# Two-layer macaron transformer with gated feed-forwards around causal multi-head attention

A Trainium2 kernel in Tile, and a series of changes to it. Each change is traced through the code, then its result is given.

The kernel keeps the activations of four 512-column chunks in SBUF and runs feed-forward f0, attention 0, feed-forwards f1 and f2, attention 1 and feed-forward f3 over them. In attention, each group of four heads of one query chunk is one `n`; `load` stacks split BF16 parts of q and k from DRAM scratch, `mx_unit` finds row maxima, `st_pair` and `exp_pair` build the exponentials, and `av_part` sums them against `va`, whose ones column yields the divisor. The list `slots` gives 160 steps; the maxima of later groups are threaded into the steps of earlier ones through `maxima`, and `load_to` runs three steps ahead. PE, Activation, DVE and Pool are listed in `tc.manual_schedule` and keep the code's order, while tile dependencies order them against each other and against the DMAs on the sync queue. Pools on the left and right sides of SBUF open and close as the stages change.

## The inputs

The reference program's inputs, by name, type and shape:

~~~text
L0_attn_x: float32 [1, 2048, 256]
L0_attn_W_qkv: float32 [256, 768]
L0_attn_W_o: float32 [256, 256]
L0_ffn_w_gate_up: float32 [2048, 256]
L0_ffn_w_proj: float32 [256, 1024]
L1_attn_Wq: float32 [256, 256]
L1_attn_bq: float32 [256]
L1_attn_Wk: float32 [256, 256]
L1_attn_bk: float32 [256]
L1_attn_Wv: float32 [256, 256]
L1_attn_bv: float32 [256]
L1_attn_Wo: float32 [256, 256]
L1_attn_bo: float32 [256]
L1_ffn_w_gate: float32 [256, 1024]
L1_ffn_w_up: float32 [256, 1024]
L1_ffn_w_down: float32 [1024, 256]
~~~

## The kernel

This version passes the check below.

~~~python
from collections import deque
from contextlib import ExitStack
import ml_dtypes
import numpy as np
import concourse.bass as bass
import concourse.tile as tile
from concourse import mybir
from concourse._compat import with_exitstack
from concourse.masks import make_identity
F32 = mybir.dt.float32
BF16 = mybir.dt.bfloat16
AF = mybir.ActivationFunctionType
ALU = mybir.AluOpType
AX = mybir.AxisListType
PSUM = bass.MemoryType.PSUM
P = 128
S = 2048
E = 256
DC = E // P
H = 16
D = E // H
SLOT = 32
G = 4
F = 1024
FC = F // P
CH = 512
NCH = S // CH
T = CH // P
MASK = -1.0e30
Q_PARTS = (0, 0, 1, 1, 0, 2)
K_PARTS = (0, 1, 0, 1, 2, 0)
TERMS = len(Q_PARTS)
RM = TERMS * D
ROWS = {0: RM + 9, 1: RM + 3}
HB = H // DC
@with_exitstack
def macaron_kernel(ctx: ExitStack, tc: tile.TileContext, a, out):
    nc = tc.nc
    cpool = ctx.enter_context(tc.tile_pool(name="const", bufs=1))
    wpool = ctx.enter_context(tc.tile_pool(name="weights", bufs=1))
    xpool = ctx.enter_context(tc.tile_pool(name="x", bufs=1))
    ps2 = ctx.enter_context(tc.tile_pool(name="ps2", bufs=2, space=PSUM))
    ps3 = ctx.enter_context(tc.tile_pool(name="ps3", bufs=3, space=PSUM))
    ps1 = ctx.enter_context(tc.tile_pool(name="ps1", bufs=1, space=PSUM))
    def ps_pair(name):
        return ps2.tile([P, 2, CH], F32, tag="pair", name=name)
    def ps_one(name):
        return ps3.tile([P, CH], F32, tag="one", name=name)
    def ps_acc(name):
        return ps1.tile([P, CH], F32, tag="acc", name=name)
    ctx.enter_context(
        tc.manual_schedule(
            engines={
                mybir.EngineType.PE,
                mybir.EngineType.Activation,
                mybir.EngineType.DVE,
                mybir.EngineType.Pool,
            }
        )
    )
    xs = [xpool.tile([P, DC, CH], F32, tag=f"x{c}", name=f"x{c}") for c in range(NCH)]
    xns = [xpool.tile([P, DC, CH], F32, tag=f"xn{c}", name=f"xn{c}") for c in range(NCH)]
    def load_x(c, engine):
        engine.dma_start(
            out=xs[c], in_=a["xT"][:, c * CH : (c + 1) * CH].rearrange("(dc p) s -> p dc s", p=P)
        )
    ident = cpool.tile([P, P], F32, name="ident")
    make_identity(nc, ident)
    ident_b = cpool.tile([P, P], BF16, name="ident_b")
    nc.vector.tensor_copy(ident_b, ident)
    mask_qk = cpool.tile([P, P], BF16, name="mask_qk")
    mask_kq = cpool.tile([P, P], BF16, name="mask_kq")
    for mask, step, row in ((mask_qk, -1, 1), (mask_kq, 1, -1)):
        nc.gpsimd.memset(mask, 0.0)
        nc.gpsimd.affine_select(
            out=mask, in_=mask, compare_op=ALU.is_ge, fill=MASK, base=0, pattern=[[step, P]],
            channel_multiplier=row,
        )
    half_m = cpool.tile([P, P], BF16, name="half_m")
    nc.vector.memset(half_m, 0.0)
    nc.vector.memset(half_m[0:64, 0:64], 1.0)
    nc.vector.memset(half_m[64:128, 64:128], 1.0)
    mean_m = cpool.tile([P, P], F32, name="mean_m")
    nc.vector.memset(mean_m, 1.0 / E)
    ones_m = cpool.tile([P, P], F32, name="ones_m")
    nc.vector.memset(ones_m, 1.0)
    eps_ln = cpool.tile([P, 1], F32, name="eps_ln")
    nc.vector.memset(eps_ln, 1e-5)
    eps_rms = cpool.tile([P, 1], F32, name="eps_rms")
    nc.vector.memset(eps_rms, 4 * float(np.finfo(np.float32).eps))
    lpool = ctx.enter_context(tc.tile_pool(name="ln", bufs=1))
    dram = ctx.enter_context(tc.tile_pool(name="scratch", bufs=1, space=bass.MemoryType.DRAM))
    ffn0_scope = ExitStack()
    w0pool = ffn0_scope.enter_context(tc.tile_pool(name="weights0", bufs=1, side="right"))
    wgu0 = w0pool.tile([P, DC, 2 * F], BF16, name="wgu0")
    wp0 = w0pool.tile([P, FC, E], BF16, name="wp0")
    raw_scope = ExitStack()
    rp = raw_scope.enter_context(tc.tile_pool(name="quant_raw", bufs=6, side="right"))
    qp = raw_scope.enter_context(tc.tile_pool(name="quant", bufs=3, side="right"))
    def quantize(i):
        if i < 4 * DC:
            n, dc = (0, 2, 1, 3)[i // DC], i % DC
            raw = rp.tile([P, 512], F32, tag="raw", name=f"raw{i}")
            nc.sync.dma_start(
                out=raw, in_=a["w_gu0"][dc * P : (dc + 1) * P, n * 512 : (n + 1) * 512]
            )
            dst = wgu0[:, dc, n * 512 : (n + 1) * 512]
        else:
            n = i - 4 * DC
            raw = rp.tile([P, 2, E], F32, tag="raw", name=f"raw{i}")
            nc.sync.dma_start(
                out=raw,
                in_=a["w_p0"][n * 2 * P : (n + 1) * 2 * P, :].rearrange("(fc p) d -> p fc d", p=P),
            )
            raw = raw.rearrange("p f d -> p (f d)")
            dst = wp0[:, 2 * n : 2 * n + 2, :].rearrange("p f d -> p (f d)")
        aw = qp.tile([P, 512], BF16, tag="aw", bufs=4, name=f"aw{i}")
        nc.scalar.activation(aw, raw, AF.Abs)
        sg = qp.tile([P, 512], BF16, tag="sg", bufs=4, name=f"sg{i}")
        nc.scalar.activation(sg, raw, AF.Sign)
        yield
        ps = ps_acc(f"psq{i}")
        nc.tensor.matmul(ps, lhsT=half_m, rhs=aw, start=True, stop=True)
        yield
        sc = qp.tile([P, 512], BF16, tag="sc", name=f"sc{i}")
        nc.vector.tensor_scalar(sc, ps, 1.0 / 64.0, 1e-8, ALU.mult, ALU.max)
        big = qp.tile([P, 512], BF16, tag="big", name=f"big{i}")
        nc.vector.scalar_tensor_tensor(big, sc, 257.0 / 512.0, aw, ALU.mult, ALU.is_lt)
        df = qp.tile([P, 512], BF16, tag="df", name=f"df{i}")
        nc.vector.tensor_tensor(df, sc, aw, ALU.subtract)
        q = qp.tile([P, 512], BF16, tag="q", name=f"q{i}")
        nc.vector.tensor_tensor(q, big, sg, ALU.mult)
        wh = qp.tile([P, 512], BF16, tag="wh", name=f"wh{i}")
        nc.vector.tensor_tensor(wh, aw, df, ALU.add)
        nc.vector.tensor_tensor(dst, wh, q, ALU.mult)
        yield
    def load_attn(layer):
        wqkv = wpool.tile([P, DC, 3 * E], F32, tag="wqkv", name=f"wqkv{layer}")
        nc.sync.dma_start(out=wqkv, in_=a[f"w_qkv{layer}"].rearrange("(dc p) f -> p dc f", p=P))
        wo = wpool.tile([P, G // 2, E], F32, tag="wo", name=f"wo{layer}")
        nc.sync.dma_start(out=wo, in_=a[f"w_o{layer}"].rearrange("(q p) d -> p q d", p=P))
        return wqkv, wo
    background = deque()
    held = deque()
    pending = [0] * NCH
    def draw(work):
        while work and next(work[0], "end") == "end":
            work.popleft()
    def pull():
        for work in list(background)[:2]:
            if next(work, "end") == "end":
                background.remove(work)
    def ready(c):
        while pending[c]:
            pull()
    def root(ps, eps, scale, name):
        tt = lpool.tile([P, CH // SLOT, SLOT], F32, tag="tt", name=f"tt_{name}")
        nc.vector.transpose(tt.rearrange("p b s -> p (b s)"), ps)
        r = lpool.tile([P, CH // SLOT], F32, tag="r", bufs=3, name=f"r_{name}")
        nc.scalar.activation(r, tt[:, :, 0], AF.Sqrt, bias=eps, scale=scale)
        return r
    def spread(r, pool, bufs, name):
        nc.vector.reciprocal(r, r)
        sd = pool.tile([P, CH], F32, tag="sd", bufs=bufs, name=f"sd_{name}")
        nc.vector.transpose(
            sd.rearrange("p (b s) -> p b s", s=SLOT),
            r.unsqueeze(2).to_broadcast([P, CH // SLOT, SLOT]),
        )
        return sd
    def high(t):
        t = t.bitcast(BF16)
        return t.rearrange(
            "p a (n two) -> p a n two" if len(t.shape) == 3 else "p (n two) -> p n two", two=2
        )[..., 1]
    def low(t):
        t = t.bitcast(BF16)
        return t.rearrange(
            "p a (n two) -> p a n two" if len(t.shape) == 3 else "p (n two) -> p n two", two=2
        )[..., 0]
    def split(c, hp, name):
        xn = xns[c]
        mid = hp.tile([P, DC, CH], F32, tag="xmid", bufs=2, name=f"xm_{name}")
        nc.vector.tensor_tensor(mid, xn, high(xn), ALU.subtract)
        nc.vector.tensor_tensor(low(xn), mid, high(mid), ALU.subtract)
        return high(xn), high(mid), low(xn)
    def layernorm(c, name):
        pending[c] += 1
        def pieces():
            x, xn = xs[c], xns[c]
            s = lpool.tile([P, CH], F32, tag="s", bufs=2, name=f"s_{name}")
            nc.gpsimd.tensor_tensor(s, x[:, 0, :], x[:, 1, :], ALU.add)
            yield
            yield
            pm = ps_one(f"pm_{name}")
            nc.tensor.matmul(pm, lhsT=mean_m, rhs=s, start=True, stop=True)
            xc = lpool.tile([P, DC, CH], F32, tag="xc", bufs=2, name=f"xc_{name}")
            nc.vector.tensor_tensor(
                xc, x, pm.unsqueeze(1).to_broadcast([P, DC, CH]), ALU.subtract
            )
            nc.scalar.activation(xn, xc, AF.Square)
            v = lpool.tile([P, CH], F32, tag="s", bufs=2, name=f"v_{name}")
            nc.gpsimd.tensor_tensor(v, xn[:, 0, :], xn[:, 1, :], ALU.add)
            yield
            yield
            pv = ps_one(f"pv_{name}")
            nc.tensor.matmul(pv, lhsT=mean_m, rhs=v, start=True, stop=True)
            r = root(pv, eps_ln, 1.0, f"ln_{name}")
            yield
            sd = spread(r, lpool, 2, f"ln_{name}")
            for dc in range(DC):
                nc.gpsimd.tensor_tensor(xn[:, dc, :], xc[:, dc, :], sd, ALU.mult)
            pending[c] -= 1
            yield
        return pieces()
    def gate_up(xn, wgu, f, name):
        pg = ps_pair(f"pg_{name}")
        for half in range(2):
            for dc in range(DC):
                nc.tensor.matmul(
                    pg[:, half, :],
                    lhsT=wgu[:, dc, half * F + f * P : half * F + (f + 1) * P],
                    rhs=xn[:, dc, :],
                    start=dc == 0,
                    stop=dc == DC - 1,
                )
        return pg
    def down(po, h, w, dc, fs):
        for f in fs:
            nc.tensor.matmul(
                po,
                lhsT=w[:, f, dc * P : (dc + 1) * P],
                rhs=h[:, f, :],
                start=f == 0,
                stop=f == FC - 1,
            )
    def gate_up0(xp, f, name):
        pg = ps_pair(f"pg_{name}")
        for half in range(2):
            for part in range(3):
                for dc in range(DC):
                    nc.tensor.matmul(
                        pg[:, half, :],
                        lhsT=wgu0[:, dc, half * F + f * P : half * F + (f + 1) * P],
                        rhs=xp[part][:, dc, :],
                        start=part == 0 and dc == 0,
                        stop=part == 2 and dc == DC - 1,
                    )
        return pg
    def member(pg, to, hp, name):
        sl = hp.tile([P, CH], F32, tag="sl", bufs=2, name=f"sl_{name}")
        nc.scalar.activation(sl, pg[:, 0, :], AF.Silu)
        nc.vector.tensor_tensor(to, sl, pg[:, 1, :], ALU.mult)
    def steps0(c, xp, h, hp, own, name):
        ss = own.tile([P, CH], F32, tag="ss", bufs=2, name=f"ss_{name}")
        mids = [hp.tile([P, 4, CH], F32, tag="hr", bufs=4, name=f"hm_{name}_{q}") for q in range(2)]
        def last_part(f):
            m = mids[f // 4][:, f % 4, :]
            nc.vector.tensor_tensor(low(h[:, f, :]), m, high(m), ALU.subtract)
        for f in range(FC):
            member(gate_up0(xp, f, f"{name}_{f}"), h[:, f, :], hp, f"{name}_{f}")
            m = mids[f // 4][:, f % 4, :]
            nc.vector.tensor_tensor(m, h[:, f, :], high(h[:, f, :]), ALU.subtract)
            if f == 0:
                nc.gpsimd.tensor_tensor(ss, h[:, f, :], h[:, f, :], ALU.mult)
            else:
                sq = own.tile([P, CH], F32, tag="sq", bufs=2, name=f"sq_{name}_{f}")
                nc.scalar.activation(sq, h[:, f, :], AF.Square)
                nc.gpsimd.tensor_tensor(ss, ss, sq, ALU.add)
                last_part(f - 1)
            yield
        last_part(FC - 1)
        parts = [
            (high(h[:, f, :]), high(mids[f // 4][:, f % 4, :]), low(h[:, f, :])) for f in range(FC)
        ]
        return ss, parts
    def tail0(c, ss, parts, hp, name):
        yield
        pss = ps_one(f"pss_{name}")
        nc.tensor.matmul(pss, lhsT=ones_m, rhs=ss, start=True, stop=True)
        r = root(pss, eps_rms, 4.0 / F, f"rms_{name}")
        yield
        inv = spread(r, hp, 1, f"rms_{name}")
        for dc in range(DC):
            po = ps_one(f"po_{name}_{dc}")
            for f in range(FC):
                for part in range(3):
                    nc.tensor.matmul(
                        po,
                        lhsT=wp0[:, f, dc * P : (dc + 1) * P],
                        rhs=parts[f][part],
                        start=f == 0 and part == 0,
                        stop=f == FC - 1 and part == 2,
                    )
            y = hp.tile([P, CH], F32, tag="y", bufs=1, name=f"y_{name}_{dc}")
            nc.vector.tensor_tensor(y, po, inv, ALU.mult)
            nc.gpsimd.tensor_tensor(xs[c][:, dc, :], y, xs[c][:, dc, :], ALU.add)
            yield
    def steps1(c, h, hp, name, sparse):
        for q in range(FC // 4):
            hr = hp.tile([P, 4, CH], F32, tag="hr", bufs=4, name=f"hr_{name}_{q}")
            for r in range(4):
                f = 4 * q + r
                member(gate_up(xns[c], w1[0], f, f"{name}_{f}"), hr[:, r, :], hp, f"{name}_{f}")
                if r == 3:
                    sparse.append(sparsify(h[:, 4 * q : 4 * q + 4, :], hr, hp, f"{name}_{q}"))
                yield
    def sparsify(h, hr, hp, name):
        ab = h
        nc.scalar.activation(ab, hr, AF.Abs)
        ge = hp.tile([P, 6, CH], BF16, tag="ge", bufs=1, name=f"ge_{name}")
        at = 0
        for m in range(3):
            n = 3 - m
            nc.vector.tensor_tensor(
                ge[:, at : at + n, :],
                ab[:, m : m + 1, :].to_broadcast([P, n, CH]),
                ab[:, m + 1 : 4, :],
                ALU.is_ge,
            )
            at += n
            if m == 0:
                yield
        ct = hp.tile([P, 4, CH], BF16, tag="ct", bufs=2, name=f"ct_{name}")
        nc.gpsimd.tensor_tensor(ct[:, 0, :], ge[:, 0, :], ge[:, 1, :], ALU.add)
        nc.gpsimd.tensor_tensor(ct[:, 0, :], ct[:, 0, :], ge[:, 2, :], ALU.add)
        nc.gpsimd.tensor_tensor(ct[:, 1, :], ge[:, 0, :], ge[:, 3, :], ALU.subtract)
        nc.gpsimd.tensor_tensor(ct[:, 1, :], ct[:, 1, :], ge[:, 4, :], ALU.subtract)
        yield
        nc.vector.tensor_tensor(ct[:, 2:4, :], ge[:, 1:3, :], ge[:, 3:5, :], ALU.add)
        nc.vector.tensor_tensor(ct[:, 2, :], ct[:, 2, :], ge[:, 5, :], ALU.subtract)
        nc.vector.tensor_tensor(ct[:, 3, :], ct[:, 3, :], ge[:, 5, :], ALU.add)
        bounds = ((2.0, ALU.is_ge), (-1.0, ALU.is_le), (0.0, ALU.is_le), (1.0, ALU.is_le))
        for r in (2, 3, 0, 1):
            bound, op = bounds[r]
            nc.vector.scalar_tensor_tensor(h[:, r, :], ct[:, r, :], bound, hr[:, r, :], op, ALU.mult)
            if r == 2:
                yield
        yield
    def tail1(c, h, name, at_end):
        pos = [ps_acc(f"po_{name}_0"), ps_one(f"po_{name}_1")]
        for fs in (range(FC // 2), range(FC // 2, FC)) if at_end else (range(FC),):
            for dc in range(DC):
                down(pos[dc], h, w1[1], dc, fs)
                if fs[-1] == FC - 1:
                    nc.vector.scalar_tensor_tensor(
                        xs[c][:, dc, :], pos[dc], 0.5, xs[c][:, dc, :], ALU.mult, ALU.add
                    )
                yield
    def feed_forwards(stages, beside, own=None):
        with tc.tile_pool(name=f"ffn_{stages[0][1]}", bufs=1) as hp:
            tail = None
            sparse = deque()
            xp = None
            own = own or hp
            for s, (kind, stage, order) in enumerate(stages):
                for at, c in enumerate(order):
                    ready(c)
                    name = f"{stage}_{c}"
                    h = hp.tile([P, FC, CH], F32, tag="h", bufs=2, name=f"h_{name}")
                    if kind == 0:
                        work = steps0(c, xp or split(c, own, name), h, hp, own, name)
                        xp = None
                    else:
                        work = steps1(c, h, hp, name, sparse)
                    for f in range(FC):
                        next(work)
                        quantize_on()
                        pull()
                        if tail and f in tail[0]:
                            next(tail[1])
                            if f == tail[0][-1]:
                                tail[2]()
                                tail = None
                        draw(sparse)
                        quantize_on()
                        if kind == 0 and f >= FC - 2 and not xp and at + 1 < NCH:
                            b = order[at + 1]
                            if not pending[b]:
                                xp = split(b, own, f"{stage}_{b}")
                        beside(s, at, f)
                    def done(c=c, s=s):
                        if s == len(stages) - 1:
                            ending(c, stages[s][1])
                        else:
                            background.append(layernorm(c, f"{stages[s + 1][1]}_{c}"))
                    if kind == 0:
                        try:
                            next(work)
                        except StopIteration as end:
                            tail = ((0, 1, 2, 3), tail0(c, *end.value, own, name), done)
                    else:
                        last = s == len(stages) - 1 and c == order[-1]
                        tail = ((4, 5), tail1(c, h, name, last), done)
            for k, _ in enumerate(tail[1]):
                while k == 1 and sparse:
                    draw(sparse)
            tail[2]()
    def attention(layer, following):
        wqkv, wo = attn_w[layer]
        VW = D + 1
        rows = ROWS[layer]
        with ExitStack() as st:
            ka = st.enter_context(tc.tile_pool(name=f"ka{layer}", bufs=1, side="right"))
            parts = {
                (w, c): dram.tile([DC, TERMS, P, CH], BF16, name=f"d{w}{layer}_{c}")
                for w in "kq"
                for c in range(NCH)
            }
            def values(pool, c):
                return pool.tile(
                    [P, T, H * VW + SLOT - VW], F32, tag=f"va{c}", name=f"va{layer}_{c}"
                )
            va = [values(ka, 0)]
            done = set()
            turns = {}
            def prep_qk(c, what):
                ready(c)
                if what == "k" and c > 0:
                    nc.gpsimd.memset(va[c], 1.0)
                at = 0 if what == "q" else DC
                name = f"{layer}_{what}{c}"
                dn = ka.tile([P, DC, CH], F32, tag="dn", bufs=2 - layer, name=f"dn{name}")
                pt = [
                    ka.tile([P, DC, CH], BF16, tag=f"part{j}", bufs=1, name=f"p{j}{name}")
                    for j in range(3)
                ]
                for i in range(DC):
                    pp = ps_one(f"pp{name}_{i}")
                    for dc in range(DC):
                        nc.tensor.matmul(
                            pp,
                            lhsT=wqkv[:, dc, (at + i) * P : (at + i + 1) * P],
                            rhs=xns[c][:, dc, :],
                            start=dc == 0,
                            stop=dc == DC - 1,
                        )
                    if layer == 0:
                        nc.scalar.copy(pt[0][:, i, :], pp)
                        nc.vector.tensor_tensor(dn[:, i, :], pp, pt[0][:, i, :], ALU.subtract)
                    else:
                        nc.scalar.activation(
                            dn[:, i, :], pp, AF.Identity, bias=b_qk[:, at + i : at + i + 1]
                        )
                    if i == 0:
                        yield
                if layer == 1:
                    sw = ka.tile([P, DC, CH], F32, tag="sw", bufs=1, name=f"sw_{what}{c}")
                    for o in range(2):
                        nc.sync.dma_start(
                            out=sw[o * 64 : o * 64 + 64, :, :],
                            in_=dn[64 - o * 64 : 128 - o * 64, :, :],
                        )
                    if turns.get("of") != c:
                        turns["of"] = c
                        turns["cs"] = ka.tile(
                            [P, 2, CH], F32, tag="cs", bufs=1, name=f"cs_{what}{c}"
                        )
                        nc.sync.dma_start(
                            out=turns["cs"], in_=a["cos_sin"][:, :, c * CH : (c + 1) * CH]
                        )
                    cs = turns["cs"]
                    yield
                    yield
                    nc.vector.tensor_tensor(
                        dn, dn, cs[:, 0:1, :].to_broadcast([P, DC, CH]), ALU.mult
                    )
                    for i in range(DC):
                        nc.gpsimd.tensor_tensor(sw[:, i, :], sw[:, i, :], cs[:, 1, :], ALU.mult)
                    yield
                    nc.vector.tensor_tensor(dn, dn, sw, ALU.add)
                    nc.scalar.copy(pt[0], dn)
                    nc.vector.tensor_tensor(dn, dn, pt[0], ALU.subtract)
                nc.scalar.copy(pt[1], dn)
                nc.gpsimd.tensor_tensor(pt[2], dn, pt[1], ALU.subtract)
                for j in range(3):
                    for m, part in enumerate(Q_PARTS if what == "q" else K_PARTS):
                        if part == j:
                            nc.sync.dma_start(
                                out=parts[what, c][:, m, :, :].rearrange("i p t -> p i t"),
                                in_=pt[j],
                            )
                done.add((what, c))
                yield
            def prep_v(c):
                ready(c)
                for t in range(0, T, 2):
                    pp = ps_one(f"pv{layer}_{c}_{t}").rearrange("p (t f) -> p t f", t=2)
                    for i in range(2):
                        for dc in range(DC):
                            nc.tensor.matmul(
                                pp[:, i, :],
                                lhsT=xns[c][:, dc, (t + i) * P : (t + i + 1) * P],
                                rhs=wqkv[:, dc, 2 * E : 3 * E],
                                start=dc == 0,
                                stop=dc == DC - 1,
                            )
                    for i in range(2):
                        vs = va[c][:, t + i, 0 : H * VW].rearrange("p (h d) -> p h d", d=VW)[:, :, 0:D]
                        pv = pp[:, i, :].rearrange("p (h d) -> p h d", d=D)
                        if layer == 0:
                            nc.scalar.copy(vs, pv)
                        else:
                            nc.vector.tensor_tensor(
                                vs, pv, b_v.rearrange("p (h d) -> p h d", d=D), ALU.add
                            )
                    if t + 2 == T:
                        done.add(("v", c))
                    yield
            def first():
                nc.gpsimd.memset(va[0], 1.0)
                yield
                for work in (prep_qk(0, "k"), prep_qk(0, "q"), prep_v(0)):
                    yield from work
            yield first()
            kv = st.enter_context(tc.tile_pool(name=f"kv{layer}", bufs=1))
            ap = st.enter_context(tc.tile_pool(name=f"at{layer}", bufs=2))
            va += [values(kv, c) for c in range(1, NCH)]
            acc = ps_acc(f"pav{layer}")
            zts = {}
            zs = {}
            qs = {}
            ks = {}
            def load(n, kc):
                c, g = divmod(n, G)
                def stack(to, what, of, extra):
                    nc.sync.dma_start(
                        out=to[0:RM],
                        in_=parts[what, of][g // 2]
                        .rearrange("m (d u) t -> (m d) u t", u=HB)[:, g % 2 * 4 : g % 2 * 4 + 4, :],
                    )
                    nc.sync.dma_start(out=to[RM:rows], in_=extra[0 : rows - RM])
                need("k", kc)
                ks[n, kc] = kv.tile(
                    [P, 4, CH], BF16, tag="kd" if kc == c else "ko", bufs=4 if kc == c else 5,
                    name=f"k{layer}_{n}_{kc}",
                )
                stack(ks[n, kc], "k", kc, a["k_rows"][c - kc])
                if n not in qs:
                    need("q", c)
                    qs[n] = kv.tile([P, 4, CH], BF16, tag="q", bufs=4, name=f"q{layer}_{n}")
                    stack(qs[n], "q", c, a["q_rows"][g])
            mxs = {}
            negs = {}
            turned_max = set()
            def mx_unit(n, t, kc, heads):
                c, g = divmod(n, G)
                if n not in mxs:
                    mxs[n] = ap.tile([P, T, 4, NCH], F32, tag="mx", bufs=4, name=f"mx{layer}_{n}")
                w = (t + 1) * P if kc == c else CH
                for hh in heads:
                    pq = ps_one(f"pq{layer}_{n}_{t}_{kc}_{hh}")[:, 0:w]
                    nc.tensor.matmul(
                        pq,
                        lhsT=qs[n][0:rows, hh, t * P : (t + 1) * P],
                        rhs=ks[n, kc][0:rows, hh, 0:w],
                        start=True,
                        stop=kc < c,
                    )
                    if kc == c:
                        nc.tensor.matmul(
                            pq[:, w - P : w], lhsT=ident_b, rhs=mask_qk, start=False, stop=True
                        )
                    nc.vector.tensor_reduce(mxs[n][:, t, hh, kc : kc + 1], pq, AX.X, ALU.max)
            def mx_end(n):
                c = n // G
                ng = ap.tile([P, T, 3, 4], F32, tag="neg", name=f"neg{layer}_{n}")
                nc.vector.tensor_reduce(
                    ng[:, :, 0, :], mxs.pop(n)[:, :, :, 0 : c + 1], AX.X, ALU.max, negate=True
                )
                top = ng.bitcast(BF16).rearrange("p t m (h two) -> p t m h two", two=2)[..., 1]
                for m in range(2):
                    nc.vector.tensor_tensor(
                        ng[:, :, m + 1, :], ng[:, :, m, :], top[:, :, m, :], ALU.subtract
                    )
                negs[n] = top
            def mx_turn(n):
                pt = ps_one(f"ptm{layer}_{n}")[0:12, :]
                top = negs.pop(n)
                for t in range(T):
                    nc.tensor.matmul(
                        pt[:, t * P : (t + 1) * P],
                        lhsT=top[:, t, :, :].rearrange("p m h -> p (m h)"),
                        rhs=ident_b,
                        start=True,
                        stop=True,
                    )
                qx = ap.tile([12, CH], BF16, tag="qx", bufs=2, name=f"qx{layer}_{n}")
                nc.scalar.copy(qx, pt)
                for m in range(3):
                    nc.sync.dma_start(out=qs[n][RM + m : RM + m + 1, :, :], in_=qx[4 * m : 4 * m + 4, :])
                turned_max.add(n)
            def banks(name, apart):
                if not apart:
                    pair = ps_pair(name)
                    return pair, [pair[:, i, :] for i in range(2)]
                return None, [ps_one(f"{name}_{i}") for i in range(2)]
            def st_pair(n, kb, hp, apart=False):
                c, g = divmod(n, G)
                kc, t = divmod(kb, T)
                lo = t * P if kc == c else 0
                pair, ps = banks(f"pst{layer}_{n}_{kb}_{hp}", apart)
                for i in range(2):
                    hh = 2 * hp + i
                    nc.tensor.matmul(
                        ps[i][:, lo:CH],
                        lhsT=ks[n, kc][0:rows, hh, t * P : (t + 1) * P],
                        rhs=qs[n][0:rows, hh, lo:CH],
                        start=True,
                        stop=kc < c,
                    )
                    if kc == c:
                        nc.tensor.matmul(
                            ps[i][:, lo : lo + P], lhsT=ident_b, rhs=mask_kq, start=False, stop=True
                        )
                return pair, ps
            def exp_pair(n, kb, hp, scores):
                pair, ps = scores
                c, g = divmod(n, G)
                kc, t = divmod(kb, T)
                lo = t * P if kc == c else 0
                pT = ap.tile([P, 2, CH], F32, tag="pT", bufs=5, name=f"pT{layer}_{n}_{kb}_{hp}")
                if pair is not None:
                    nc.scalar.activation(pT[:, :, lo:CH], pair[:, :, lo:CH], AF.Exp, scale=0.25)
                else:
                    for i in range(2):
                        nc.scalar.activation(pT[:, i, lo:CH], ps[i][:, lo:CH], AF.Exp, scale=0.25)
                return pT
            def av_part(n, kb, pTs, part):
                c, g = divmod(n, G)
                kc, t = divmod(kb, T)
                lo = t * P if kc == c else 0
                mid = (lo + CH) // 2 if CH - lo > CH // 2 else CH
                a, b = ((lo, mid), (mid, CH))[part]
                if a < b:
                    for hh in range(4):
                        v0 = (4 * g + hh) * VW
                        nc.tensor.matmul(
                            acc[hh * SLOT : (hh + 1) * SLOT, a:b],
                            lhsT=va[kc][:, t, v0 : v0 + SLOT],
                            rhs=pTs[hh // 2][:, hh % 2, a:b],
                            start=kb == 0 and part == 0,
                            stop=kb == (c + 1) * T - 1,
                            skip_group_check=True,
                        )
                if part == 0 and kc == c:
                    divide(n, t)
            def divide(n, t):
                c, g = divmod(n, G)
                q, r = divmod(g, 2)
                if (c, q) not in zts:
                    zts[c, q] = ap.tile(
                        [P, CH // SLOT, SLOT], F32, tag="zt", name=f"zt{layer}_{c}_{q}"
                    )
                yt = ap.tile([P, P // SLOT, SLOT], F32, tag="yt", bufs=3, name=f"yt{layer}_{n}_{t}")
                nc.vector.transpose(
                    yt.rearrange("p b s -> p (b s)"), acc[:, t * P : (t + 1) * P]
                )
                rd = ap.tile([P, P // SLOT], F32, tag="rd", bufs=3, name=f"rd{layer}_{n}_{t}")
                nc.vector.reciprocal(rd, yt[:, :, D])
                nc.gpsimd.tensor_tensor(
                    zts[c, q][:, t * T : (t + 1) * T, r * D : (r + 1) * D],
                    yt[:, :, 0:D],
                    rd.unsqueeze(2).to_broadcast([P, P // SLOT, D]),
                    ALU.mult,
                )
            def turn_back(c, q):
                if q == 0:
                    zs[c] = ap.tile([P, G // 2, CH], F32, tag="z", bufs=1, name=f"z{layer}_{c}")
                nc.vector.transpose(zs[c][:, q, :], zts.pop((c, q)).rearrange("p b s -> p (b s)"))
            def output(c, dc):
                po = ps_one(f"pwo{layer}_{c}_{dc}")
                for q in range(G // 2):
                    nc.tensor.matmul(
                        po,
                        lhsT=wo[:, q, dc * P : (dc + 1) * P],
                        rhs=zs[c][:, q, :],
                        start=q == 0,
                        stop=q == G // 2 - 1,
                    )
                if layer == 0:
                    nc.vector.tensor_tensor(xs[c][:, dc, :], po, xs[c][:, dc, :], ALU.add)
                else:
                    nc.vector.scalar_tensor_tensor(
                        xs[c][:, dc, :], po, b_o[:, dc : dc + 1], xs[c][:, dc, :], ALU.add, ALU.add
                    )
                if dc == DC - 1:
                    (background if c == 0 else held).append(
                        layernorm(c, f"{following}_{c}")
                    )
            groups = range(NCH * G)
            slots = []
            first = []
            for n in groups:
                first.append(len(slots))
                slots += [(n, kb) for kb in range((n // G + 1) * T)]
            LEAD = 3
            maxima = {}
            def put(slot, n, t, kc):
                maxima.setdefault(max(slot, -1), []).append((n, t, kc))
            def whole(n):
                return [(n, t, kc) for kc in range(n // G) for t in range(T)] + [(n, 3, n // G)]
            for t in range(T):
                put(-1, 0, t, 0)
            for n in groups[1:]:
                for j, t in enumerate((2, 1, 0)):
                    put(first[n - 1] - LEAD + j, n, t, n // G)
            for c in range(NCH):
                units = [u for n in groups[c * G + 1 : (c + 1) * G + 1] for u in whole(n)]
                places = [i for i, (n, kb) in enumerate(slots) if n // G == c and kb <= c * T]
                if c == 0:
                    places = range(first[G] - LEAD)
                if c == NCH - 1:
                    places = [i for i in places if slots[i][0] < groups[-1]]
                for j, u in enumerate(units):
                    put(places[j * len(places) // len(units)], *u)
            later = []
            now = [0]
            def at(steps, fn, *args):
                later.append((now[0] + steps, fn, args))
            def run_due(all_of=False):
                while True:
                    due = [x for x in later if all_of or x[0] <= now[0]]
                    if not due:
                        return
                    later.remove(due[0])
                    due[0][1](*due[0][2])
            preps = deque()
            def step():
                draw(preps)
            def need(*what):
                while what not in done:
                    assert preps, what
                    step()
            left = {}
            for units in maxima.values():
                for u in units:
                    left[u[0]] = left.get(u[0], 0) + 1
            def mx_next(unit, heads):
                n, t, kc = unit
                mx_unit(n, t, kc, heads)
                if 3 in heads:
                    left[n] -= 1
                    if not left[n]:
                        mx_end(n)
                        at(1, mx_turn, n)
            uses = {}
            for i in sorted(maxima):
                for n, t, kc in maxima[i]:
                    uses.setdefault((n, kc), i)
            uses = deque(uses.items())
            def load_to(slot):
                while uses and uses[0][1] <= slot:
                    load(*uses.popleft()[0])
            load_to(-1)
            preps.extend((prep_qk(1, "k"), prep_qk(1, "q"), prep_v(1)))
            for unit in maxima[-1]:
                mx_next(unit, (0, 1, 2, 3))
                step()
                now[0] += 1
                run_due()
            unsummed = deque()
            pairs = [0]
            def turned(n):
                if n % 2 == 1:
                    c, q = divmod(n // 2, G // 2)
                    at(2, turn_back, c, q)
                    if q == G // 2 - 1:
                        for dc in range(DC):
                            at(3 + dc, output, c, dc)
            def sums(i, part):
                while unsummed and unsummed[0][::2] <= (i, part):
                    _, unit, p = unsummed.popleft()
                    n, kb, _ = unit
                    need("v", kb // T)
                    av_part(*unit, p)
                    if p == 1 and kb == (n // G + 1) * T - 1:
                        turned(n)
            for i, (n, kb) in enumerate(slots):
                c = n // G
                if kb == 0 and n % G == 0 and 0 < c < NCH - 1:
                    preps.extend((prep_qk(c + 1, "k"), prep_qk(c + 1, "q"), prep_v(c + 1)))
                if n not in turned_max:
                    run_due(all_of=True)
                load_to(i + 3)
                units = maxima.get(i, [])
                pTs = [None, None]
                if units:
                    for hp in (1, 0):
                        ps = st_pair(n, kb, hp)
                        mx_next(units[0], (2 - 2 * hp, 3 - 2 * hp))
                        pTs[hp] = exp_pair(n, kb, hp, ps)
                        sums(i - 2 + (hp == 0), hp)
                else:
                    both = []
                    for hp in (1, 0):
                        both.append(st_pair(n, kb, hp, pairs[0] % 3 == 2))
                        pairs[0] += 1
                    for hp, ps in zip((1, 0), both):
                        pTs[hp] = exp_pair(n, kb, hp, ps)
                    sums(i - 1, 1)
                unsummed.extend((i, (n, kb, pTs), part) for part in range(2))
                for unit in units[1:]:
                    mx_next(unit, (0, 1, 2, 3))
                run_due()
                if preps and (c <= 1 or i % 2):
                    step()
                    if c == 0 and i % 2:
                        draw(background)
                else:
                    pull()
                now[0] += 1
            sums(len(slots), 1)
            run_due(all_of=True)
            background.extend(held)
            held.clear()
    def ending(c, stage):
        if stage == "f3":
            nc.sync.dma_start(
                out=out[:, c * CH : (c + 1) * CH].rearrange("(dc p) s -> p dc s", p=P), in_=xs[c]
            )
        else:
            background.append(layernorm(c, f"after_{stage}_{c}"))
    def quantizer():
        tiles = [quantize(i) for i in range(6 * DC)]
        for i in range(3):
            next(tiles[i])
        for i, q in enumerate(tiles):
            next(q)
            if i + 3 < len(tiles):
                next(tiles[i + 3])
            yield
            next(q)
            yield
    quants = [quantizer()]
    def quantize_on():
        if quants and next(quants[0], "end") == "end":
            quants.clear()
    begun = []
    def begin(layer, following):
        att = attention(layer, following)
        begun[:] = att, next(att)
    def beside0(s, at, f):
        if not quants and not begun:
            raw_scope.close()
            begin(0, "f1")
        if at == NCH - 1:
            next(begun[1], None)
    def beside1(s, at, f):
        if s == 1 and at == 0 and f == FC // 2:
            own.close()
            ffn0_scope.close()
            begin(1, "f3")
        if s == 1 and (at == NCH - 1 or at == NCH - 2 and f >= FC // 2):
            next(begun[1], None)
    def attend():
        att, first = begun
        for _ in first:
            pass
        next(att, None)
        begun.clear()
    load_x(0, nc.scalar)
    ln = layernorm(0, "f0_0")
    for k in range(6):
        next(ln)
        if k in (0, 2, 4, 5):
            next(quants[0])
            next(quants[0])
    for c in range(1, NCH):
        load_x(c, nc.scalar)
        background.append(layernorm(c, f"f0_{c}"))
    attn_w = {0: load_attn(0)}
    w1 = None
    feed_forwards([(0, "f0", range(NCH))], beside0)
    attend()
    attn_w[1] = load_attn(1)
    w1pool = ctx.enter_context(tc.tile_pool(name="weights1", bufs=1))
    wgu1 = w1pool.tile([P, DC, 2 * F], F32, name="wgu1")
    nc.sync.dma_start(out=wgu1, in_=a["w_gu1"].rearrange("(dc p) f -> p dc f", p=P))
    wd1 = w1pool.tile([P, FC, E], F32, name="wd1")
    nc.sync.dma_start(out=wd1, in_=a["w_d1"].rearrange("(fc p) d -> p fc d", p=P))
    w1 = (wgu1, wd1)
    b_qk = w1pool.tile([P, 2 * DC], F32, name="b_qk")
    b_v = w1pool.tile([P, E], F32, name="b_v")
    b_o = w1pool.tile([P, DC], F32, name="b_o")
    for t, k in ((b_qk, "b_qk1"), (b_v, "b_v1"), (b_o, "b_o1")):
        nc.sync.dma_start(out=t, in_=a[k])
    own = ExitStack()
    own0 = own.enter_context(tc.tile_pool(name="own0", bufs=1, side="right"))
    feed_forwards([(0, "f1", range(NCH)), (1, "f2", range(NCH))], beside1, own0)
    attend()
    feed_forwards([(1, "f3", range(NCH))], lambda s, at, f: None)
def _constants():
    f32 = np.float32
    slope4 = 4 * (2.0 ** (-8.0 / np.arange(1, H + 1))).astype(f32)
    theta = np.power(10000.0, -(np.arange(0, D, 2) / D))
    angles = np.arange(S, dtype=f32)[None, :] * theta.astype(f32)[:, None]
    cos_sin = np.stack([np.cos(angles), np.sin(angles)], 1)
    cos_sin = np.stack([cos_sin * np.array([[1.0], [-1.0]], f32), cos_sin]).repeat(HB, axis=1)
    k_rows = np.ones((NCH, 9, 4, CH), f32)
    k_rows[:, 3:6] = np.arange(CH) - CH // 2
    k_rows[:, 6:9] = -CH * np.arange(NCH)[:, None, None, None]
    q_rows = np.zeros((G, 9, 4, CH), f32)
    rest = slope4.reshape(G, 4, 1)
    for j in range(3):
        part = rest.astype(ml_dtypes.bfloat16).astype(f32)
        q_rows[:, 3 + j] = q_rows[:, 6 + j] = part
        rest = rest - part
    return {
        "k_rows": k_rows.astype(ml_dtypes.bfloat16),
        "q_rows": q_rows.astype(ml_dtypes.bfloat16),
        "cos_sin": cos_sin.reshape(P, 2, S).astype(f32),
    }
def _by_feature(w):
    n = w.shape[0] if w.ndim > 1 else 1
    return w.reshape(n, DC, HB, D // 2, 2).transpose(0, 1, 4, 3, 2).reshape(w.shape)
def _pairs(w):
    return w.reshape(G // 2, 2, 4, D, -1).transpose(0, 2, 1, 3, 4).reshape(H * D, -1)
def kernel(**inputs):
    import concourse.bacc as _bacc
    import concourse.tile as _tile
    from concourse import mybir as _mybir
    from concourse.bass_utils import run_bass_kernel_spmd as _run
    v = {k: np.asarray(x) for k, x in inputs.items()}
    def grouped(w):
        return w.reshape(FC // 4, P, 4, -1).transpose(0, 2, 1, 3).reshape(F, -1)
    arrays = {
        "xT": v["L0_attn_x"][0].T,
        "w_gu0": v["L0_ffn_w_gate_up"].T,
        "w_p0": v["L0_ffn_w_proj"].T,
        "w_qkv0": np.concatenate(
            [
                _by_feature(v["L0_attn_W_qkv"][:, 0:E]),
                _by_feature(v["L0_attn_W_qkv"][:, E : 2 * E]),
                v["L0_attn_W_qkv"][:, 2 * E :],
            ],
            axis=1,
        ),
        "w_o0": _pairs(v["L0_attn_W_o"]),
        "w_gu1": np.concatenate(
            [grouped(v["L1_ffn_w_gate"].T).T, grouped(v["L1_ffn_w_up"].T).T], axis=1
        ),
        "w_d1": grouped(v["L1_ffn_w_down"]),
        "w_qkv1": np.concatenate(
            [_by_feature(v["L1_attn_Wq"].T), _by_feature(v["L1_attn_Wk"].T), v["L1_attn_Wv"].T],
            axis=1,
        ),
        "b_qk1": np.concatenate(
            [_by_feature(v["L1_attn_bq"]), _by_feature(v["L1_attn_bk"])]
        ).reshape(2 * DC, P).T,
        "b_v1": np.tile(v["L1_attn_bv"], (P, 1)),
        "w_o1": _pairs(v["L1_attn_Wo"].T),
        "b_o1": v["L1_attn_bo"].reshape(DC, P).T,
    }
    arrays.update(_constants())
    arrays = {f"in_{k}": np.ascontiguousarray(x) for k, x in arrays.items()}
    nc = _bacc.Bacc("TRN2", target_bir_lowering=False, num_devices=1)
    args = {
        k[3:]: nc.dram_tensor(k, x.shape, _mybir.dt.from_np(x.dtype), kind="ExternalInput").ap()
        for k, x in arrays.items()
    }
    out = nc.dram_tensor("out_dram", (E, S), F32, kind="ExternalOutput").ap()
    with _tile.TileContext(nc) as tc:
        macaron_kernel(tc, args, out)
    r = _run(nc, [arrays], core_ids=[0])
    return np.ascontiguousarray(r.results[0]["out_dram"].T)[None]
~~~

## The check

Each version is built for the chip and then run in the instruction-level simulator with its race detector on. The run must end, and the outputs must be finite and agree with the reference within bounds. A version can fail by a data race (a PSUM bank conflict among them), a semaphore race, a deadlock, NaN or inf, wrong values, a read of memory that it has not written, or a refusal by the build. The simulator fills memory that was never written with NaN and refuses most reads of bytes that still belong to an earlier tile. Tile gives a tile its slot at its first write; tiles of one tag take their slots in the order in which the code first writes them, while other ready work may be reordered; a deadlock over slots is found when the kernel is built.

## Change 1, to the kernel above

~~~diff
--- before.py
+++ after.py
@@ -419,7 +419,7 @@
                     nc.gpsimd.memset(va[c], 1.0)
                 at = 0 if what == "q" else DC
                 name = f"{layer}_{what}{c}"
-                dn = ka.tile([P, DC, CH], F32, tag="dn", bufs=2 - layer, name=f"dn{name}")
+                dn = ka.tile([P, DC, CH], F32, tag="dn", bufs=2, name=f"dn{name}")
                 pt = [
                     ka.tile([P, DC, CH], BF16, tag=f"part{j}", bufs=1, name=f"p{j}{name}")
                     for j in range(3)
@@ -537,7 +537,7 @@
                 stack(ks[n, kc], "k", kc, a["k_rows"][c - kc])
                 if n not in qs:
                     need("q", c)
-                    qs[n] = kv.tile([P, 4, CH], BF16, tag="q", bufs=4, name=f"q{layer}_{n}")
+                    qs[n] = kv.tile([P, 4, CH], BF16, tag="q", bufs=3, name=f"q{layer}_{n}")
                     stack(qs[n], "q", c, a["q_rows"][g])
             mxs = {}
             negs = {}
~~~

The change gives the `dn` tag two buffers in both layers, where layer 1 had one, and cuts the `q` tag from four buffers to three. Two things are to be checked: whether `ka` with the second layer-1 `dn` buffer fits in SBUF beside the pools open with it, and whether three `q` slots let every `load` get its tile without waiting on work ordered behind it.

In layer 1 the pools `const`, `weights`, `x`, `ln` and `weights1` take 85.8 KiB per partition. `ka1` grows from 22.5 to 26.5 KiB, which beside `ffn_f1` at 82 KiB makes 194.3. In attention `kv1` is 61.5 KiB and `at1` about 33, making 206.8. The Trainium skill's page "SBUF — State Buffer" gives about 208 KiB usable, so `ka` fits.

In layer 0, `qs[0]`, `qs[1]` and `qs[2]` take the three `q` slots. Group 0 owns steps 0 to 3, so `qs[3]` gets its slot after the `st_pair` calls of step 3. `qs[4]` must then have the slot of `qs[1]`, read by `st_pair` through step 7; `qs[2]` is read through step 11 and `qs[3]` through step 15.

`put` places `(4, 0, 0)` at `3 * 13 // 8`, step 4. There its matmul on `qs[4]` stands between `st_pair(1, 0, 1)` and `st_pair(1, 0, 0)`. PE keeps code order: it waits for the DMA into `qs[4]`, that DMA waits for the slot of `qs[1]`, and that slot waits for matmuls behind the one that is waiting. The circle is closed.

Verdict: it deadlocks.

Result: the version deadlocked.

~~~text
DeadlockException: Deadlock detected!
Tile wqkv1_7753 (needed by I-7754, InstDMACopy from kernel.py::139) is waiting for a slot of tag 'wqkv' of pool 'weights' (bufs=1); all of that tag's slots are held by wqkv0_246.
Tile wo1_7755 (needed by I-7756, InstDMACopy from kernel.py::141) is waiting for a slot of tag 'wo' of pool 'weights' (bufs=1); all of that tag's slots are held by wo0_248.
Tile q0_4_1788 (needed by I-1789, InstDMACopy from kernel.py::526) is waiting for a slot of tag 'q' of pool 'kv0' (bufs=3); all of that tag's slots are held by q0_1_1541, q0_2_1734, q0_3_1740.
Tile k0_5_1_2275 (needed by I-2276, InstDMACopy from kernel.py::526) is waiting for a slot of tag 'kd' of pool 'kv0' (bufs=4); all of that tag's slots are held by k0_1_0_1538, k0_2_0_1731, k0_3_0_1737, k0_4_1_2073.
[cut]
~~~

## Change 2, to the kernel above

~~~diff
--- before.py
+++ after.py
@@ -537,7 +537,7 @@
                 stack(ks[n, kc], "k", kc, a["k_rows"][c - kc])
                 if n not in qs:
                     need("q", c)
-                    qs[n] = kv.tile([P, 4, CH], BF16, tag="q", bufs=4, name=f"q{layer}_{n}")
+                    qs[n] = kv.tile([P, 4, CH], BF16, tag="q", bufs=5, name=f"q{layer}_{n}")
                     stack(qs[n], "q", c, a["q_rows"][g])
             mxs = {}
             negs = {}
~~~

The change raises the `q` tag in `kv` from four buffers to five, in both layers. Two things are to be checked: whether `kv` with the added buffer fits in SBUF beside the other pools open during `attention` in each layer, and whether each `qs[n]` keeps its slot until the last `st_pair` of its group has read it.

One `q` buffer is 4 × 512 BF16 values, 4 KiB per partition, so `kv` grows from 65.5 to 69.5 KiB. In layer 0 the pools `const`, `weights`, `x` and `ln` take 60.75 KiB, `weights0` 12, `ka0` 18.5 and `at0` about 33. With `kv0` the sum is 193.7 KiB, inside the 208 KiB or so that the Trainium skill's page "SBUF — State Buffer" calls usable.

In layer 1 `weights0` is closed, but `weights1` adds 25.06 KiB, and `ka1` is 22.5 because it also holds `sw` and `cs`. Before `at1` the pools hold 60.75 + 25.06 + 22.5 + 69.5 = 177.8 KiB, leaving about 30. `at1` needs five `pT` of 4 KiB, 4 KiB each for `zt` and `z`, 2 for `qx`, 1.5 for `yt`, 1 for `mx` and about 0.5 for `neg` and `rd`: nearly 33 KiB.

The slots themselves are safe: `qs[0]` is last read at step 3, and `qs[5]` is first read at step 13. What fails is room, since `at1` cannot be placed.

Verdict: the build refuses it.

Result: the version was refused by the build.

~~~text
ValueError: Not enough space for pool "at1" with 32.96875 kb per partition, max_allocated=0 in MemoryType.SB. There was 30.03125 kb per partition left
  Pool allocated at kernel.py:516
  line 963, in kernel: macaron_kernel(tc, args, out)
~~~

## Change 3, to the kernel above

~~~diff
--- before.py
+++ after.py
@@ -419,7 +419,7 @@
                     nc.gpsimd.memset(va[c], 1.0)
                 at = 0 if what == "q" else DC
                 name = f"{layer}_{what}{c}"
-                dn = ka.tile([P, DC, CH], F32, tag="dn", bufs=2 - layer, name=f"dn{name}")
+                dn = ka.tile([P, DC, CH], F32, tag="dn", bufs=2, name=f"dn{name}")
                 pt = [
                     ka.tile([P, DC, CH], BF16, tag=f"part{j}", bufs=1, name=f"p{j}{name}")
                     for j in range(3)
@@ -537,7 +537,7 @@
                 stack(ks[n, kc], "k", kc, a["k_rows"][c - kc])
                 if n not in qs:
                     need("q", c)
-                    qs[n] = kv.tile([P, 4, CH], BF16, tag="q", bufs=4, name=f"q{layer}_{n}")
+                    qs[n] = kv.tile([P, 4, CH], BF16, tag="q", bufs=5, name=f"q{layer}_{n}")
                     stack(qs[n], "q", c, a["q_rows"][g])
             mxs = {}
             negs = {}
~~~

The change gives the `dn` tag two buffers in both layers, where layer 1 had one, and raises the `q` tag from four buffers to five. Two things are to be checked: whether `ka` with a second layer-1 `dn` buffer fits in SBUF beside the feed-forward pool open with it, and whether `kv` with five `q` buffers fits beside that `ka` and the layer-1 weights.

`begin(1, "f3")` opens `ka1` after `own.close()` and `ffn0_scope.close()`, while `ffn_f1` is still open. The standing pools `const`, `weights`, `x`, `ln` and `weights1` hold 85.8 KiB per partition. `ffn_f1` holds 32 for `h`, 32 for `hr`, 4 for `sl`, 6 for `ge` and 8 for `ct`, 82 KiB in all. A second `dn` of 4 KiB takes `ka1` from 22.5 to 26.5, so the sum is 194.3 KiB. That lies under the 208 KiB or so usable by the Trainium skill's page "SBUF — State Buffer".

When attention 1 goes on, `ffn_f1` is gone and `kv1` opens with 13.5 KiB of `va`, 16 of `kd`, 20 of `ko` and 20 of `q`: 69.5 KiB. Standing pools, `ka1` and `kv1` then make 181.8 KiB and leave about 26. `at1`, opened next, needs nearly 33, of which the five `pT` buffers alone take 20.

Before the change the total was 206.8 KiB, a margin near 1 KiB. Either added 4 KiB buffer exceeds it alone; both are met at the same pool, `at1`.

Verdict: the build refuses it.

Result: the version was refused by the build.

~~~text
ValueError: Not enough space for pool "at1" with 32.96875 kb per partition, max_allocated=0 in MemoryType.SB. There was 26.03125 kb per partition left
  Pool allocated at kernel.py:516
  line 963, in kernel: macaron_kernel(tc, args, out)
~~~

## Change 4, to the kernel above

~~~diff
--- before.py
+++ after.py
@@ -531,7 +531,7 @@
                     nc.sync.dma_start(out=to[RM:rows], in_=extra[0 : rows - RM])
                 need("k", kc)
                 ks[n, kc] = kv.tile(
-                    [P, 4, CH], BF16, tag="kd" if kc == c else "ko", bufs=4 if kc == c else 5,
+                    [P, 4, CH], BF16, tag="kd" if kc == c else "ko", bufs=3 if kc == c else 6,
                     name=f"k{layer}_{n}_{kc}",
                 )
                 stack(ks[n, kc], "k", kc, a["k_rows"][c - kc])
~~~

The change cuts the `kd` tag from four buffers to three and raises the `ko` tag from five to six. Two things are to be checked: whether three `kd` slots let each diagonal `load` get its tile without waiting on work ordered behind it, and whether `kv` with the new split of buffers fits in SBUF in both layers.

Each group `n` loads one `kd` tile, last read by `st_pair` in the group's final step. With three slots, group `n` takes the slot of group `n - 3`. Group 0 ends at step 3, and the first reader of `k[3, 0]` is unit `(3, 3, 0)`, also at step 3. There `maxima[3]` is `(2, 0, 0)` then `(3, 3, 0)`, and the second runs in the loop over `units[1:]`, after both `st_pair` calls on PE. From group 4 on, the first diagonal unit stands at `first[n - 1] - LEAD`: step 9 against 7 for groups 4 and 1, 13 against 11 for 5 and 2, 21 against 15 for 6 and 3, and six steps or more apart after. Each tile waits only for earlier PE work.

With six `ko` slots, every tile's first reader comes at least 13 steps after the last reader of the tile six before it; `k[13, 1]` starts at step 100 and `k[11, 0]` ends at 87.

`kd` and `ko` take 12 + 24 KiB, the same 36 as 16 + 20. Layer 1 totals 206.8 KiB and layer 0 189.7, under the usable 208 or so.

Verdict: it passes the check.

Result: the version passed the check.

## Change 5, to the kernel above

~~~diff
--- before.py
+++ after.py
@@ -545,7 +545,7 @@
             def mx_unit(n, t, kc, heads):
                 c, g = divmod(n, G)
                 if n not in mxs:
-                    mxs[n] = ap.tile([P, T, 4, NCH], F32, tag="mx", bufs=4, name=f"mx{layer}_{n}")
+                    mxs[n] = ka.tile([P, T, 4, NCH], F32, tag="mx", bufs=3, name=f"mx{layer}_{n}")
                 w = (t + 1) * P if kc == c else CH
                 for hh in heads:
                     pq = ps_one(f"pq{layer}_{n}_{t}_{kc}_{hh}")[:, 0:w]
@@ -563,7 +563,7 @@
                     nc.vector.tensor_reduce(mxs[n][:, t, hh, kc : kc + 1], pq, AX.X, ALU.max)
             def mx_end(n):
                 c = n // G
-                ng = ap.tile([P, T, 3, 4], F32, tag="neg", name=f"neg{layer}_{n}")
+                ng = ka.tile([P, T, 3, 4], F32, tag="neg", bufs=1, name=f"neg{layer}_{n}")
                 nc.vector.tensor_reduce(
                     ng[:, :, 0, :], mxs.pop(n)[:, :, :, 0 : c + 1], AX.X, ALU.max, negate=True
                 )
~~~

The change moves the `mx` and `neg` tiles from `ap` to `ka`, with three buffers for `mx` instead of four and one for `neg` instead of two. Two things are to be checked: whether `mx_end` and `mx_turn` free the `mx` and `neg` slots before the code's order needs them again, and whether the larger `ka` fits in SBUF beside the pools open with it.

An `mx` tile is first written by DVE in `mx_unit` and last read by DVE in `mx_end`. Group 2 ends at step 3 before `(3, 3, 0)` starts group 3, which runs to step 7; group 4 runs from step 4 to 11. Those two overlap. Every later group ends before the next begins: 13–19, 20–26, 27–33, 34–44 and so on. At most two of the three slots are ever live at once.

A `neg` tile is written in `mx_end` and last read by PE in `mx_turn`, queued with `at(1, mx_turn, n)` and issued within the next step. Group 0 is turned before group 1's first unit. After that `mx_end` falls at steps 0, 3, 7, 11, 19, 26 and on, at least three apart. Each write to the single slot thus waits only for PE work earlier in the code, and no circle forms.

`ka` gains 768 + 192 bytes. Beside `ffn_f0` the sum becomes 180.2 KiB, beside `ffn_f1` 191.25. In attention 1 `ap` loses 1408 bytes, so the total falls to 206.3 KiB, under the usable 208 or so.

Verdict: it passes the check.

Result: the version passed the check.
